# A change to a kernel

A Trainium2 kernel in raw Bass. Each change is traced through the code before it is run; then its result is given, and at the end why.

## The inputs

From the reference program:

~~~python
kernel_name = 'mk_gps_d1_gnn_r8_c30f04'
~~~

The reference program's inputs, by name, type and shape:

~~~text
x: float32 [1250, 512]
src: int32 [20000]
dst: int32 [20000]
L0_gnn_eps: float32 []
L0_gnn_W1: float32 [512, 1024]
L0_gnn_b1: float32 [1024]
L0_gnn_g1: float32 [1024]
L0_gnn_be1: float32 [1024]
L0_gnn_W2: float32 [1024, 512]
L0_gnn_b2: float32 [512]
L0_gnn_g2: float32 [512]
L0_gnn_be2: float32 [512]
L0_mix_Wq: float32 [512, 512]
L0_mix_bq: float32 [512]
L0_mix_Wk: float32 [512, 512]
L0_mix_bk: float32 [512]
L0_mix_Wv: float32 [512, 512]
L0_mix_bv: float32 [512]
L0_mix_Wp: float32 [512, 512]
L0_mix_bp: float32 [512]
L0_ffn_hash_proj: float32 [4, 512, 64]
L0_ffn_W1: float32 [64, 512, 256]
L0_ffn_W2: float32 [64, 256, 512]
~~~

## The kernel

This version passes the check below. Parts that the changes do not touch are left out, as marked.

~~~python
import concourse.bass as bass
from concourse import mybir
from contextlib import ExitStack
import math
F32 = mybir.dt.float32
I32 = mybir.dt.int32
U32 = mybir.dt.uint32
BF16 = mybir.dt.bfloat16
F16 = mybir.dt.float16
F32R = mybir.dt.float32r
ALU = mybir.AluOpType
ACT = mybir.ActivationFunctionType
AX = mybir.AxisListType
N = 1250
NT = 10
D = 512
HID = 1024
NE = 20000
ET = 157
WIN = 28
WMAX, KSLOT = 44, 960
OHG = 4
SPREAD = 15
BATCH = [(0, 1), (1, 3), (3, 6), (6, 10)]
ROOTS = 2
NEWTON = 14
NX, NY = 6, 4
CH = [(0, 418), (418, 416), (834, 416)]
NEXP = 64
CAP = 156
FILL = 10
def rows(i):
    return min(128, N - 128 * i)
def window(t, m):
    a, b = 128 * t, min(128 * (t + m), NE)
    sigma = math.sqrt(128 * m) * N * max(a + b, 256) / (NE * NE)
    return 2 * math.ceil((N * (b * b - a * a) / (NE * NE) + 2 + 6 * sigma) / 2)
# ... lines 38 to 50 left out
GRP = edge_groups()
NG = len(GRP)
def front_schedule():
    due = []
    def at(t, *step):
        due.append((t, len(due), step))
# ... lines 57 to 134 left out
LATE = 3
GROUPS = [(0, 4), (4, 8), (8, NT)]
ARGMAX = [(0, 3), (3, 6), (6, 8), (8, NT)]
def route_order():
    order = [("lgp", i) for i in range(5)]
    for i in range(NT):
        order += [("lgp", i)] if i >= 5 else []
        order += [("lgt", i), ("lgc", i)]
        order += [("am", q) for q, (_, e) in enumerate(ARGMAX) if e == i + 1]
    for i in range(NT):
        order += [("rt", i), ("xac", i)]
    return order + [("pick",)]
def bank_plan(order):
    filled, plan = [0] * 8, {}
    def fill(key, *banks):
        for b in banks:
            filled[b] += 1
        plan[key] = [(b, filled[b]) for b in banks]
# ... lines 153 to 193 left out
    for key in keys:
        fill(key, nb % 8)
        nb += 1
    for key in ("below0", "below1", "slots", "most"):
        fill(key, nb % 8)
        nb += 1
# ... lines 200 to 205 left out
def expert_order():
    order = [("tr", 0)]
    for r in range(32):
        order += [("tr", r + 1)] if r + 1 < 32 else []
        order.append(("up", r))
        order += [("down", r - 1)] if r >= 2 else []
        order.append(("hid", r))
        order += [("down", 0)] if r == 0 else []
    return order + [("down", 31)]
def eviction_order():
    order = expert_order()
    for r in range(32 - LATE, 31):
        order.remove(("down", r))
        order.insert(order.index(("hid", r + 1)) + 1, ("down", r))
    return order
def gnn_mix_moe(nc, x_in, edg_in, chk_in, wcol_in, low_in, w1g, w2g, wqkvp, hp_in, vec_in, brow_in, cst_in, we_in, out):
    xn_d = nc.dram_tensor("xn_rows", [N, D], F32, kind="Internal").ap()
    xx_d = nc.dram_tensor("xx_rows", [N, D], F32, kind="Internal").ap()
    y_d = nc.dram_tensor("y_rows", [2 * N, D], F32, kind="Internal").ap()
    with ExitStack() as ctx:
        def sb(name, shape, dt=F32):
            return ctx.enter_context(nc.sbuf_tensor(name, shape, dt))
        def sem(name):
            return ctx.enter_context(nc.semaphore("s_" + name))
        mm, transpose = nc.tensor.matmul, nc.tensor.transpose
        V, A, G = nc.vector, nc.scalar, nc.gpsimd
        SPLIT, END = 20240, 44204
        cuts = [0, 5000, 10000, SPLIT, 27896, 32896, 36992, END]
        with ExitStack() as names:
            ROUND = [names.enter_context(nc.sbuf_tensor(f"ROUND_{q}", [128, cuts[q + 1] - cuts[q]], F32R))
# ... lines 236 to 238 left out
        def big(first, size):
            return BIG1[:, first:first + size] if first < SPLIT else BIG2[:, first - SPLIT:first - SPLIT + size]
        def rounded(first, size):
            q = max(k for k in range(len(ROUND)) if cuts[k] <= first)
            return ROUND[q][:, first - cuts[q]:first - cuts[q] + size]
        def by(ap, k):
            return ap.rearrange("p (k n) -> p k n", k=k)
        XA = sb("XA", [128, NT, D])
        CST = sb("CST", [128, 743])
        VEC = sb("VEC", [128, 45])
        XG4 = sb("XG4", [128, D])
        KSUM = sb("KSUM", [128, D])
        KVB = sb("KVB", [128, 4, 128])
        KSB = sb("KSB", [128, 4, 128])
        EXTRA = sb("EXTRA", [128, 4096])
        KS32 = by(EXTRA[:, 2048:2176], 4)
        EDG = by(EXTRA[:, 2176:2176 + 2 * ET].bitcast(I32), 2)
        LOROW = sb("LOROW", [1, NG], I32)
        FLAG = sb("FLAG", [1, 4])
        FLAGI = sb("FLAGI", [1, 4], I32)
        EST = sb("EST", [128, 4])
        DC = sb("DC", [128, 2])
        IC = sb("IC", [128, 2], I32)
        ST = sb("ST", [128, NT, 6])
        MV = sb("MV", [128, NT, 2])
        RR = sb("RR", [128, NT])
        NM = sb("NM", [128, NT])
        RP1 = sb("RP1", [128, NT])
        BST = sb("BST", [128, 2, 3, 6])
        BMV = sb("BMV", [128, 2, 8])
        NEG1 = sb("NEG1", [128, 1])
        BQ1 = sb("BQ1", [128, 4])
        OPE = sb("OPE", [128, 1])
        EPS = sb("EPS", [128, 1])
        TRIB = sb("TRIB", [128, 128], BF16)
        ONEB = sb("ONEB", [128, 128], BF16)
        TIDX = sb("TIDX", [128, 32], I32)
        SCIDX = sb("SCIDX", [128, 32], I32)
        PS = ctx.enter_context(nc.psum_tensor("PS", [128, 8, 512], F32))
        IDN = CST[:, 0:128]
        TRI = CST[:, 128:256]
        IOTA = CST[:, 256:544]
        BD = CST[:, 544:672]
        VAL = CST[:, 672:682]
        AID = CST[:, 682:702]
        ONE = CST[:, 742:743]
# ... lines 285 to 288 left out
        XT, HTL, HTH = by(big(XT0, 5000), 4), by(rounded(XT0, 5000), 4), by(rounded(XT0 + 5000, 5000), 4)
        HTHf = HTH.bitcast(F32)
        XN, XNL, XNH = by(big(XN0, 5120), NT), by(rounded(XN0, 5120), NT), by(rounded(XN0 + 5120, 5120), NT)
        XNHf, XNLf = XNH.bitcast(F32), XNL.bitcast(F32)
        AT16 = by(big(AT0, 6250).bitcast(F16), NT)
        ATR = [rounded(AT0 + 6400 + 418 * s, 418) for s in range(3)]
        QT = by(big(QT0, 5000), 4)
        QZL, QZH = by(rounded(QT0, 5000), 4), by(rounded(RW0, 5000), 4)
        QZHf = QZH.bitcast(F32)
        GTS = by(big(KK0, 2048), 4)
        TMP = by(big(TM0, 2048), 4)
        WV = by(big(TM0, 2048), 4)
        WK, WQ = by(big(RW0, 2048), 4), by(big(RW0 + 2048, 2048), 4)
        PHI = [TMP[:, 0, :], TMP[:, 2, :], big(KK0, 512), big(KK0 + 512, 512)]
        BK, BP = big(BR0, 512), KSB[:, :, :].rearrange("p r e -> p (r e)")
        KEYOH = by(big(XT0 + 5000, OHG * KSLOT // 2).bitcast(F16), OHG)
        SRCOH = big(XT0 + 7240, OHG * 256).bitcast(F16).rearrange("p (g m w) -> p g m w", g=OHG, m=4)
        KEYF, SMF, NSM = (big(XT0 + 8264 + ET * q, ET) for q in range(3))
        IOTA16 = big(XT0 + 5000 + OHG * KSLOT // 2, NT * WMAX // 2).bitcast(F16)
        DIF = by(big(XT0 + 8884, 512).bitcast(F16), 8)
        WP = by(big(OH0, 2048), 4)
        CHK, WCOL = by(big(QT0 + 4100, 2 * ET).bitcast(I32), 2), big(QT0 + 4100 + 3 * ET, ET)
        NWV = by(big(QT0 + 4900, 16), 4)
        SELB = big(XT0 + 9868, 128)
        KBI, REL, ORD = (big(XT0 + 9396 + ET * q, ET) for q in range(3))
        FRWi = big(QT0 + 4100 + 2 * ET, ET)[0:1, :].bitcast(I32)
        ZR = [XG4[:, 0:418], KVB[:, :, :].rearrange("p r e -> p (r e)")[:, 0:418], XG4[:, 0:418]]
        ML, MH = by(rounded(AT0, 2048), 4), by(rounded(AT0 + 2048, 2048), 4)
# ... lines 317 to 327 left out
        HPX = by(big(XT0 + 5000, 1028), 4)
        HP = HPX[:, :, 0:256]
        ZERO = KVB[:, :, :].rearrange("p r e -> p (r e)")
        XNF = XN
        GXW = big(TM0, 512)
        OHW = big(TM0 + 512, 256)
        IOTAW = IOTA[:, 0:250]
        TM2 = by(big(41088, 2048), 4)
        RB = big(43136, 1024)
        RT = big(XT0, 4608)
        LG = big(41232, 2560).rearrange("p (a e) -> p a e", a=4 * NT)
        WIN1, WIN2 = (big(43792 + 160 * q, 160).rearrange("p (i a b) -> p i a b", i=NT, a=4) for q in range(2))
        IOTB, REV = big(44112, 32).bitcast(BF16), big(44144, 32).bitcast(BF16)
        AHL = big(44176, 20).bitcast(BF16)
        AHI, ALO = AHL[:, 0:20], AHL[:, 20:40]
        S1 = big(18316, 1924)
        off = [0]
        def scr(n):
            off[0] += n
            return S1[:, off[0] - n:off[0]]
        IOTAQ = scr(64).bitcast(F16)
        BEFORE = scr(16).rearrange("p (a b) -> p a b", a=4)
        SAME = scr(20)
        MX, IR, RANK = scr(40), scr(40), scr(40)
        PICK = scr(80).rearrange("p (i k h) -> p i k h", i=NT, k=2)
        REST = scr(20)
        SEL = scr(10).bitcast(BF16)
        SELI, ODDI = scr(20).bitcast(I32), scr(20).bitcast(I32)
        ODD, SIGN, BASE, PAIR = scr(20), scr(20), scr(20), scr(20)
        RAW, POSf, QS = scr(20), scr(20), scr(20)
        NM2, RSTD, VHX, SQX = scr(NT), scr(32), scr(32), scr(32)
        BSX = scr(12).rearrange("p (j a) -> p j a", j=2)
        MVX = scr(4).rearrange("p (j a) -> p j a", j=2)
        SHX, NWT = scr(2).bitcast(I32), scr(2)
        FIRST = scr(1)
        QP = scr(10).bitcast(F16)
        OHS = scr(320).bitcast(BF16).rearrange("p (i e) -> p i e", i=NT)
        EQB = scr(768).bitcast(BF16).rearrange("p (a e) -> p a e", e=NEXP)
        OHE = RT[:, 0:640].bitcast(BF16).rearrange("p (i k e) -> p i k e", i=NT, k=2)
        PRD = RT[:, 640:1920].rearrange("p (i k e) -> p i k e", i=NT, k=2)
        LQ = RT[:, 1920:3200].bitcast(BF16).rearrange("p (a q) -> p a q", a=20)
        RP, RPH, RPL = (RT[:, 3200 + 320 * q:3520 + 320 * q].bitcast(BF16).rearrange("p (a r) -> p a r", a=20)
                        for q in range(3))
        VIDX = RT[:, 4200:4264].rearrange("p (a r) -> p a r", a=2)
        XG = [TM2[:, 0, :], TM2[:, 1, :], TM2[:, 2, :], XG4[:, :], big(4608, D), big(5120, D)]
        HG = S1[:, 900:1412].rearrange("p (s d) -> p s d", s=2)
        SQUARE = S1[:, 1412:1924]
        HT = TM2[:, 3, :].rearrange("p (s d) -> p s d", s=2)
        XTT = [a[:, :, :].rearrange("p r e -> p (r e)") for a in (KSB, KVB)]
        YS = [RB[:, 0:512], RB[:, 512:1024], KSUM[:, :], big(4096, D)]
        YL = big(20240, 10240).rearrange("p (i a d) -> p i a d", i=NT, a=2)
        HOT = by(rounded(KK0, 1250 * LATE), LATE)
        YHI, YLO = (by(rounded(36992 + 512 * LATE * q, 512 * LATE), LATE) for q in range(2))
        LTK, LTQ = big(36992 + 1024 * LATE, LATE), by(big(36992 + 1025 * LATE, 5 * LATE), LATE)
# ... lines 382 to 386 left out
        NR = len(ring)
        NPR = NR // 2
        HALVED = [NPR, 31]
        def slot(e):
            return e if e < NR else slot(2 * ((e - NR) // 2) + (e - NR) % 2)
# ... lines 392 to 394 left out
        def at_of(key):
            return plan[key][0]
# ... lines 397 to 408 left out
        (s_pool, s_key, s_dif, s_oh, s_soa, s_sod, s_koh, s_st, s_sq, s_rr, s_xn, s_xh, s_xl, s_res0, s_ke,
         s_phi, s_ksum, s_g, s_ope, s_qe, s_q, s_atr, s_agg, s_hth, s_htl, s_qz, s_qzl,
         s_kvt, s_mh) = (
            sem(n) for n in ("pool", "key", "dif", "oh", "soa", "sod", "koh", "st", "sq", "rr", "xn", "xh", "xl", "res0",
                             "ke", "phi", "ksum", "g", "ope", "qe", "q", "atr",
                             "agg", "hth", "htl", "qz", "qzl", "kvt", "mh"))
        s_hot, s_xz, s_nwt = sem("hot"), sem("xz"), sem("nwt")
        (s_link, s_w1h, s_w1s, s_w2s, s_nv, s_ns, s_nb, s_relu, s_h1h, s_h1s, s_xst, s_rstd, s_nm, s_sel, s_par, s_lgz, s_ohs, s_lq,
         s_tidx, s_res, s_most) = (
            sem(n) for n in ("link", "w1h", "w1s", "w2s", "nv", "ns", "nb", "relu", "h1h", "h1s", "xst", "rstd", "nm", "sel",
                             "par", "lgz", "ohs", "lq", "tidx", "res", "most"))
        fu = {n: sem("fu_" + n) for n in
              ("load", "idx", "w", "row", "xt", "xc", "up", "gelu", "down", "yc", "sc", "xg", "ys", "hid", "dve", "tab", "end", "nrm", "fin", "drop", "dy")}
        ra = {n: sem("ra_" + n) for n in ("one", "sum", "end", "x", "t", "u", "s")}
        ra.update({n: fu[n] for n in ("idx", "row", "dve")})
        M2 = CAP - 64
        EX = big(20240, 2048)
# ... lines 426 to 431 left out
        XRAW = big(26660, D)[0:M2, :]
        DROP, DIDX = big(27172, 20), big(27192, 20).bitcast(I32)
        IT, IS = big(26640, 1)[0:M2, :].bitcast(I32), big(26641, 1)[0:M2, :].bitcast(I32)
        DSTC, SRCC = EDG[:, 1, :], EDG[:, 0, :]
        NKEY = {"key": 1, "bad": 2, "flag": 3}
        TILES = [0] + [t + m for t, m, _ in GRP]
        SRC_ON_ACT = [g % 3 != 0 for g in range(NG)]
        def stored(sems, last, n):
            return [(sems[q % n], 16 * (q // n + 1)) for q in range(max(0, last - n + 1), last + 1)]
        LAST = [(31 - LATE - q) // NY + 1 for q in range(NY)]
        def conv_free(j):
            if j % NT == NT - 1:
                b, use = plan["agg", j // NT][3]
                return full[b], use
            return s_agg, (j // NT) * (NT - 1) + j % NT + 1
        def end_of_experts(eng):
            b, use = at_of(("down", 31))
            eng.wait_ge(full[b], use)
            for sm, value in stored(sd_ys, 31 - LATE, NY):
                eng.wait_ge(sm, value)
        def tensor(pe):
            def products(o, ah, al, bh, bl, first, last):
                mm(o, ah, bh, start=first, stop=False)
                mm(o, ah, bl, start=False, stop=False)
                return mm(o, al, bh, start=False, stop=last)
            def bank(key):
                b, use = at_of(key)
                if use > 1:
                    pe.wait_ge(moved[b], use - 1)
                return b, use
            for step in order:
# ... lines 463 to 584 left out
                elif kind == "wide":
                    pe.wait_ge(s_key, NKEY["flag"])
                    far = pe.value_load(FLAGI[0:1, 0:1], min_val=0, max_val=2000)
                    with pe.If(far >= WIN):
                        wide_pe(pe)
                elif kind == "m":
# ... lines 591 to 618 left out
            def rows_of_x(f):
                pe.wait_ge(s_res0, NT)
                for g, (a, e) in enumerate(GROUPS):
                    b, use = bank(("xat", f, g))
                    for i in range(a, e):
                        ins = transpose(PS[:, b, 128 * (i - a):128 * (i - a) + rows(i)], XA[0:rows(i), i, 128 * f:128 * f + 128],
                                        IDN[0:rows(i), 0:rows(i)])
                    ins.then_inc(full[b], 1)
# ... lines 627 to 693 left out
            ins.then_inc(full[b], 1)
            b, use = at_of("most")
            pe.wait_ge(moved[b], use - 1)
            pe.wait_ge(s_most, 1)
# ... lines 698 to 702 left out
            for step in ro:
                kind, r, (b, use) = step[0], step[1], at_of(step)
                s = r % 2
                pe.wait_ge(moved[b], use - 1)
                if kind == "tr":
                    pe.wait_ge(sd_xg[r % NX], 16 * (r // NX + 1))
                    for k in range(4):
                        ins = transpose(PS[:, b, 128 * k:128 * k + 128], XG[r % NX][:, 128 * k:128 * k + 128], IDN)
                elif kind == "up":
                    bt, ut = at_of(("tr", r))
                    pe.wait_ge(moved[bt], ut)
                    if r in HALVED:
                        pe.wait_ge(sd_half, 32 * (HALVED.index(r) + 1))
                    else:
                        pe.wait_ge(sd_we[r % NPR], 32 * (r // NPR + 1))
                    for k in range(4):
                        for j in range(2):
                            buf = ring[slot(2 * r + j)]
                            ins = mm(PS[64 * j:64 * j + 64, b, 0:256], XTT[s][:, 128 * k + 64 * j:128 * k + 64 * j + 64],
                                     buf[:, 256 * k:256 * k + 256], start=(k == 0), stop=(k == 3))
                elif kind == "hid":
                    bu, uu = at_of(("up", r))
                    pe.wait_ge(moved[bu], uu)
                    for f2 in range(2):
                        ins = transpose(PS[:, b, 128 * f2:128 * f2 + 128], HG[:, s, 128 * f2:128 * f2 + 128], IDN)
                else:
                    bh, uh = at_of(("hid", r))
                    pe.wait_ge(moved[bh], uh)
                    if r in HALVED:
                        pe.wait_ge(sd_we[r % NPR], 32 * (r // NPR + 1))
                    for f2 in range(2):
                        for j in range(2):
                            buf = ring[slot(2 * r + j)]
                            ins = mm(PS[64 * j:64 * j + 64, b, :], HT[:, s, 128 * f2 + 64 * j:128 * f2 + 64 * j + 64],
                                     buf[:, 1024 + 512 * f2:1024 + 512 * f2 + 512], start=(f2 == 0), stop=(f2 == 1))
                ins.then_inc(full[b], 1)
            pe.wait_ge(s_res, 1)
            most = pe.value_load(FLAGI[0:1, 1:2], min_val=0, max_val=2 * N)
            with pe.If(most >= 64):
                end_of_experts(pe)
                full_pe(pe)
            for i in range(NT + 1):
                for j, ts in ((i, range(LATE - 1)), (i - 1, range(LATE - 1, LATE))):
                    if 0 <= j < NT:
                        n, (b, use) = rows(j), at_of(("fin", j))
                        for t in ts:
                            if t == 0 and j < 8:
                                pe.wait_ge(moved[b], use - 1)
                            elif t == 0:
                                pe.wait_ge(s_res, 1 + j - 8 + 1)
                            if j == 0:
                                pe.wait_ge(s_hot, t + 1)
                                bd, ud = at_of(("down", 32 - LATE + t))
                                pe.wait_ge(moved[bd], ud)
                            mm(PS[0:n, b, :], HOT[:, t, 128 * j:128 * j + n], YHI[:, t, :], start=(t == 0), stop=False)
                            ins = mm(PS[0:n, b, :], HOT[:, t, 128 * j:128 * j + n], YLO[:, t, :], start=False,
                                     stop=(t == LATE - 1))
                        if j < i:
                            ins.then_inc(full[b], 1)
        def vector(dve):
            done = [0]
            def link(ins):
                done[0] += 1
                ins.then_inc(s_link, 1)
                dve.wait_ge(s_link, done[0])
            KBIi, SMIi = KBI.bitcast(I32), ORD.bitcast(I32)
            dve.wait_ge(sd_cst, 16)
            V.tensor_copy(IOTA16[:, 0:288], IOTA)
            V.tensor_scalar(IOTA16[:, 288:NT * WMAX], IOTA[:, 0:NT * WMAX - 288], 288.0, None, ALU.add).then_inc(s_oh, 1)
            dve.wait_ge(s_pool, 1)
            for step in order:
                kind = step[0]
                if kind == "prep" and step[1] == 0:
                    dve.wait_ge(sd_edg, 48)
                    V.tensor_scalar(KBIi, SRCC, 7, None, ALU.arith_shift_right)
                    V.tensor_tensor(REL, DSTC, CHK[:, 1, :], ALU.subtract)
                    link(V.tensor_scalar(SMIi, SRCC, 127, None, ALU.bitwise_and))
# ... lines 780 to 936 left out
                elif kind == "widev":
                    dve.wait_ge(s_key, NKEY["flag"])
                    dve.wait_ge(s_htl, 12)
                    far = dve.value_load(FLAGI[0:1, 0:1], min_val=0, max_val=2000)
                    with dve.If(far >= WIN):
                        wide_dve(dve)
                elif kind == "ml":
# ... lines 944 to 955 left out
            def residual(i):
                n, (b, use) = rows(i), at_of(("p", i))
                dve.wait_ge(moved[b], use)
                V.scalar_tensor_tensor(XA[0:n, i, :], XA[0:n, i, :], NM[0:n, i:i + 1], BP[0:n, :], ALU.add,
                                       ALU.add).then_inc(s_res0, 1)
# ... lines 961 to 991 left out
            def add_x(f):
                for g, (a, e) in enumerate(GROUPS):
                    o, w = 128 * a, min(128 * e, N) - 128 * a
                    b, use = at_of(("xat", f, g))
                    dve.wait_ge(full[b], use)
                    dve.wait_ge(s_relu, 9 + f if f < 3 else 12 + g)
                    V.tensor_tensor(H2[:, f, o:o + w], H2[:, f, o:o + w], PS[:, b, 0:w], ALU.add).then_inc(moved[b], 1)
# ... lines 999 to 1091 left out
            V.tensor_scalar(TIDX[:, :], SCIDX[:, :], 1, None, ALU.arith_shift_right).then_inc(s_tidx, 1)
            b, use = at_of("most")
            dve.wait_ge(full[b], use)
            V.tensor_reduce(FLAG[0:1, 1:2], PS[0:1, b, 0:128], AX.X, ALU.max).then_inc(moved[b], 1)
# ... lines 1096 to 1106 left out
                    ins = V.scalar_tensor_tensor(y, NWT, 1.5, y, ALU.subtract, ALU.mult)
                    if q < 2:
                        link(ins)
                ins.then_inc(s_rstd, 1)
            root(0)
            for step in eviction_order():
                kind, r, (b, use) = step[0], step[1], at_of(step)
                if kind == "hid":
                    dve.wait_ge(full[b], use)
                    if r >= 2:
                        bd, ud = at_of(("down", r - 2))
                        dve.wait_ge(full[bd], ud)
                    V.tensor_copy(HT[:, r % 2, :], PS[:, b, 0:256]).then_inc(moved[b], 1)
                    if r % 2 == 1 and r // 2 + 1 < 16:
                        root(r // 2 + 1)
                elif kind == "down":
                    dve.wait_ge(full[b], use)
                    t = r - (32 - LATE)
                    if r >= NY:
                        dve.wait_ge(sd_ys[r % NY], 16 * min(r // NY, LAST[r % NY]))
                    if t >= 0:
                        link(V.tensor_tensor(YS[r % NY], PS[:, b, :], XG[r % NX], ALU.add))
                        link(V.tensor_scalar(YHI[:, t, :], YS[r % NY], 0.5, None, ALU.mult))
                        V.scalar_tensor_tensor(YLO[:, t, :], YS[r % NY], 0.5, YHI.bitcast(F32)[:, t, :], ALU.mult,
                                               ALU.subtract).then_inc(moved[b], 1)
                    else:
                        V.tensor_tensor(YS[r % NY], PS[:, b, :], XG[r % NX], ALU.add).then_inc(moved[b], 1)
                    if r == 31 - 2 * LATE:
                        link(V.tensor_copy(LTK, TIDX[:, 32 - LATE:32]))
                        link(V.scalar_tensor_tensor(LTQ, IOTA[:, 0:5].unsqueeze(1).broadcast_to([128, LATE, 5]), -250.0,
                                                    LTK.unsqueeze(2).broadcast_to([128, LATE, 5]), ALU.mult, ALU.add))
                    if 32 - 2 * LATE <= r < 32 - LATE:
                        t = r - (32 - 2 * LATE)
                        V.tensor_tensor(HOT[:, t, :].rearrange("p (q w) -> p q w", q=5),
                                        IOTA[:, 0:250].unsqueeze(1).broadcast_to([128, 5, 250]),
                                        LTQ[:, t, :].unsqueeze(2).broadcast_to([128, 5, 250]), ALU.is_equal).then_inc(s_hot, 1)
            dve.wait_ge(s_res, 1)
            most = dve.value_load(FLAGI[0:1, 1:2], min_val=0, max_val=2 * N)
            with dve.If(most >= 64):
                end_of_experts(dve)
                full_dve(dve)
            dve.wait_ge(s_nm, NT)
            link(V.tensor_scalar(NM2, NM[:, :], -2.0, None, ALU.mult))
            for i in range(NT + 1):
                if i < NT:
                    n = rows(i)
                    dve.wait_ge(sd_row[i], 32)
                    done[0] += 1
                    V.scalar_tensor_tensor(YL[0:n, i, 0, :], YL[0:n, i, 0, :], NM2[0:n, i:i + 1], YL[0:n, i, 1, :], ALU.add,
                                           ALU.add).then_inc(s_link, 1)
                if i > 0:
                    n, (b, use) = rows(i - 1), at_of(("fin", i - 1))
                    y = YL[0:n, i - 1, 0, :]
                    dve.wait_ge(full[b], use)
                    dve.wait_ge(s_link, done[0] - (1 if i < NT else 0))
                    V.scalar_tensor_tensor(y, y, 0.5, PS[0:n, b, :], ALU.mult, ALU.add).then_inc(s_res, 1)
        def scalar(act):
            act.dma_start(CST[:, :], cst_in[:, 0:743]).then_inc(sd_cst, 16)
            act.dma_start(WK, wqkvp[0].rearrange("(k p) n -> p k n", p=128)).then_inc(sd_w["k"], 16)
            act.dma_start(VEC[:, :], vec_in[:, :]).then_inc(sd_vec, 16)
            act.dma_start(BK, brow_in[:, 0:512]).then_inc(sd_brow, 16)
            act.dma_start(BP, brow_in[:, 512:1024]).then_inc(sd_brow, 16)
            act.dma_start(SELB, cst_in[:, 743:871]).then_inc(sd_brow, 16)
            act.dma_start(WQ, wqkvp[2].rearrange("(k p) n -> p k n", p=128)).then_inc(sd_w["q"], 16)
            act.dma_start(WP, wqkvp[3].rearrange("(k p) n -> p k n", p=128)).then_inc(sd_w["p"], 16)
            for step in order:
                kind = step[0]
                if kind == "sq":
                    q = slice(*BATCH[step[1]])
                    act.wait_ge(s_st, BATCH[step[1]][1])
                    if step[1] == 0:
                        act.wait_ge(s_pool, 2)
                    A.activation(RR[:, q], MV[:, q, 1], ACT.Sqrt, bias=EPS[:, 0:1]).then_inc(s_sq, 1)
                elif kind == "xn":
                    i, n = step[1], rows(step[1])
                    act.wait_ge(s_rr, 1 + sum(i >= b for _, b in BATCH[:-1]))
                    A.activation(XN[0:n, i, :], XA[0:n, i, :], ACT.Identity, bias=NM[0:n, i:i + 1],
# ... lines 1184 to 1266 left out
            def norm(t, m, buf):
                act.wait_ge(s_nv, t + 1)
                A.activation(m[:, 3:4], m[:, 2:3], ACT.Sqrt).then_inc(s_ns, 1)
                act.wait_ge(s_nb, t + 1)
                for a, e in GROUPS if t == 11 else [(0, NT)]:
                    part = buf[:, 128 * a:min(128 * e, N)]
                    A.activation(part, part, ACT.Relu, bias=m[:, 7:8], scale=m[:, 5:6]).then_inc(s_relu, 1)
# ... lines 1274 to 1298 left out
                    act.wait_ge(full[b], use)
                    A.copy(NM[0:n, i:i + 1], PS[0:n, b, 256:257]).then_inc(s_nm, 1)
                    A.copy(LG[0:n, 4 * i:4 * i + 4, :].rearrange("p h e -> p (h e)"), PS[0:n, b, 0:256]).then_inc(moved[b], 1)
                elif kind == "xac":
                    i, n, (b, use) = step[1], rows(step[1]), at_of(("rt", step[1]))
                    act.wait_ge(full[b], use)
                    act.wait_ge(s_nm, NT)
                    A.activation(XA[0:n, i, :], PS[0:n, b, :], ACT.Identity, bias=NM[0:n, i:i + 1]).then_inc(moved[b], 1)
                    act.wait_ge(moved[b], use)
                    act.dma_start(xx_d[128 * i:128 * i + n, :], XA[0:n, i, :]).then_inc(sd_xx[i // 4], 16)
            A.activation(FIRST, EPS[:, 0:1], ACT.Gelu)
            def squares(r):
                act.wait_ge(sd_xg[r % NX], 16 * (r // NX + 1))
                if r:
                    act.wait_ge(s_xst, r)
                A.activation(SQUARE, XG[r % NX], ACT.Square, accum_out=SQX[:, r:r + 1]).then_inc(s_xst, 1)
            squares(0)
            squares(1)
            for step in ro:
                kind, r, (b, use) = step[0], step[1], at_of(step)
                s = r % 2
                if kind == "tr":
                    act.wait_ge(full[b], use)
                    if r >= 2:
                        bu, uu = at_of(("up", r - 2))
                        act.wait_ge(full[bu], uu)
                    A.copy(XTT[s][:, :], PS[:, b, :]).then_inc(moved[b], 1)
                elif kind == "up":
                    act.wait_ge(full[b], use)
                    if r >= 2:
                        bh, uh = at_of(("hid", r - 2))
                        act.wait_ge(full[bh], uh)
                    act.wait_ge(s_rstd, r // 2 + 1)
                    A.activation(HG[:, s, :], PS[:, b, 0:256], ACT.Gelu, scale=RSTD[:, r:r + 1]).then_inc(moved[b], 1)
                    if r + 2 < 32:
                        squares(r + 2)
            act.wait_ge(s_res, 1)
            most = act.value_load(FLAGI[0:1, 1:2], min_val=0, max_val=2 * N)
            with act.If(most >= 64):
                end_of_experts(act)
                full_act(act)
            for i in range(NT):
                n = rows(i)
                act.wait_ge(s_res, 1 + i + 1)
                act.dma_start(out[128 * i:128 * i + n, :], YL[0:n, i, 0, :]).then_inc(sd_out, 16)
            for g, (i, e) in enumerate(GROUPS):
                act.wait_ge(sd_xx[g], 16 * (e - i))
            act.wait_ge(sd_yz, 16 * 20)
            act.wait_ge(sd_out, 16 * NT)
        def gpsimd(pool):
            G.memset(MV[:, :, :], 1.0).then_inc(s_pool, 1)
            G.memset(big(AT0, 6250), 0.0)
            G.memset(NEG1[:, :], -1.0)
            G.memset(NWV[:, 2, :], 1.5)
            G.memset(EPS[:, :], 1e-5).then_inc(s_pool, 1)
            G.memset(ONEB[:, :], 1.0).then_inc(s_pool, 1)
            G.memset(KVB[:, 0, :], 1.0).then_inc(s_pool, 1)
            for step in order:
                kind = step[0]
                if kind == "phi":
                    i, n = step[1], rows(step[1])
                    u = PHI[i % 4][0:n, :]
                    pool.wait_ge(s_phi, i + 1)
                    if i == 0:
                        G.tensor_copy(KSUM[:, :], u).then_inc(s_ksum, 1)
                    else:
                        pool.wait_ge(s_ksum, i)
                        G.tensor_tensor(KSUM[0:n, :], KSUM[0:n, :], u, ALU.add).then_inc(s_ksum, 1)
                elif kind == "nwt":
                    q, w = slice(*BATCH[step[1]]), BATCH[step[1]][1] - BATCH[step[1]][0]
                    v, t, half, y = NWV[:, 0, 0:w], NWV[:, 1, 0:w], NWV[:, 2, 0:w], RR[:, q]
                    done = NEWTON * (step[1] - ROOTS)
                    def newton(ins):
                        nonlocal done
                        done += 1
                        ins.then_inc(s_nwt, 1)
                        pool.wait_ge(s_nwt, done)
                    pool.wait_ge(s_st, BATCH[step[1]][1])
                    newton(G.tensor_scalar(v, MV[:, q, 1], 0.5, 0.5e-5, ALU.mult, ALU.add))
                    newton(G.tensor_scalar(y.bitcast(I32), v.bitcast(I32), -0.5, float(0x5f3759df - 2 ** 22), ALU.mult, ALU.add))
# ... lines 1379 to 1383 left out
                elif kind == "wide":
                    pool.wait_ge(s_key, NKEY["flag"])
                    far = pool.value_load(FLAGI[0:1, 0:1], min_val=0, max_val=2000)
                    with pool.If(far >= WIN):
                        wide_pool(pool)
            b, use = at_of(("m", 3))
            pool.wait_ge(full[b], use)
            G.memset(ZERO, 0.0).then_inc(s_pool, 1)
            G.memset(XG4[:, 128:512], 0.0)
            G.memset(XG4[:, 0:128], 1.0 / D).then_inc(s_pool, 1)
            b, use = at_of(("h1", 7, 2))
            pool.wait_ge(full[b], use)
            G.memset(HPX[:, :, 256:257], -1.0 / D).then_inc(s_pool, 1)
            def gather_pair(r):
                G.indirect_dma_start(out=XG[r % NX], out_offset=None, in_=xx_d[:, :],
                                     in_offset=bass.IndirectOffsetOnAxis(ap=TIDX[:, r:r + 1], axis=0),
                                     bounds_check=N - 1, oob_is_err=False).then_inc(sd_xg[r % NX], 16)
            def scatter_pair(r):
                b, use = at_of(("down", r))
                pool.wait_ge(moved[b], use)
                G.indirect_dma_start(out=y_d[:, :], out_offset=bass.IndirectOffsetOnAxis(ap=SCIDX[:, r:r + 1], axis=0),
                                     in_=YS[r % NY], in_offset=None, bounds_check=2 * N - 1,
                                     oob_is_err=False).then_inc(sd_ys[r % NY], 16)
            step = [0]
            def chain(ins):
                step[0] += 1
                ins.then_inc(s_par, 1)
                pool.wait_ge(s_par, step[0])
            pool.wait_ge(s_sel, 4)
            chain(G.tensor_copy(ODD, ODDI))
            chain(G.tensor_scalar(SIGN, ODD, -2.0, 1.0, ALU.mult, ALU.add))
            chain(G.tensor_tensor(BASE, SAME, SIGN, ALU.mult))
            chain(G.tensor_tensor(BASE, BASE, ODD, ALU.subtract))
            pool.wait_ge(s_sel, 5)
            chain(G.tensor_tensor(RPH, RP, AHI.unsqueeze(2).broadcast_to([128, 20, 32]), ALU.mult))
            chain(G.tensor_tensor(RPL, RP, ALO.unsqueeze(2).broadcast_to([128, 20, 32]), ALU.mult))
            pool.wait_ge(s_tidx, 1)
            for g, (i, e) in enumerate(GROUPS):
                pool.wait_ge(sd_xx[g], 16 * (e - i))
            b, use = at_of("slots")
            pool.wait_ge(full[b], use)
            for r in range(NX):
                gather_pair(r)
            b, use = at_of("slots")
            pool.wait_ge(moved[b], use)
            pool.wait_ge(sd_yz, 16 * 20)
            for r in range(32):
                if r + NX < 32:
                    b, use = at_of(("down", r))
                    pool.wait_ge(moved[b], use)
                    late = r + NX - (32 - LATE)
                    if late >= 0:
                        G.memset(XG[r % NX], 0.0).then_inc(s_xz, 1)
                        pool.wait_ge(s_xz, late + 1)
                    gather_pair(r + NX)
                if r != 1 and r - 1 <= 31 - LATE:
                    scatter_pair(max(r - 1, 0))
            pool.wait_ge(s_res, 1)
            most = pool.value_load(FLAGI[0:1, 1:2], min_val=0, max_val=2 * N)
            with pool.If(most >= 64):
                end_of_experts(pool)
                full_pool(pool)
        def sync(sp):
            def load_expert(e):
                sp.dma_start(ring[slot(e)], we_in[e]).then_inc(sd_we[e // 2 % NPR], 16)
            def load_half(e, h):
                sp.dma_start(ring[slot(e)][:, 1024 * h:1024 * h + 1024],
                             we_in[e][:, 1024 * h:1024 * h + 1024]).then_inc(sd_we[e // 2 % NPR] if h else sd_half, 16)
            sp.dma_start(EDG[:, :, :], edg_in.rearrange("p (a t) -> p a t", a=2)).then_inc(sd_edg, 16)
            sp.dma_start(WCOL, wcol_in[:, :]).then_inc(sd_edg, 16)
            sp.dma_start(CHK[:, 0:2, :], chk_in.rearrange("p (a t) -> p a t", a=2)).then_inc(sd_edg, 16)
            for i in range(NT):
                n = rows(i)
                sp.dma_start(XA[0:n, i, :], x_in[128 * i:128 * i + n, :]).then_inc(sd_row[i], 16)
                if i == 2:
                    sp.dma_start(LOROW[:, :], low_in[:, 0:NG]).then_inc(sd_edg, 16)
                    sp.dma_start(FRWi, low_in[:, NG:NG + ET]).then_inc(sd_edg, 16)
            sp.wait_ge(s_q, 12)
            sp.dma_start(WV, wqkvp[1].rearrange("(k p) n -> p k n", p=128)).then_inc(sd_w["v"], 16)
            sp.wait_ge(s_key, NKEY["flag"])
            for b, use in plan["agg", 2]:
                sp.wait_ge(full[b], use)
            far = sp.value_load(FLAGI[0:1, 0:1], min_val=0, max_val=2000)
            with sp.If(far >= WIN):
                wide_sp(sp)
            sp.dma_start(big(XN0, 4096), w1g[:, :]).then_inc(sd_w1, 16)
            b, use = at_of(("kvt",))
            sp.wait_ge(full[b], use)
            for t in range(4):
                if t == 2:
                    for e in range(NR - 2, NR):
                        load_expert(e)
                    b, use = at_of(("p", NT - 1))
                    sp.wait_ge(full[b], use)
                sp.dma_start(W2[t], w2g.rearrange("(k p) (t n) -> t p k n", p=128, t=4)[t]).then_inc(sd_w2[t // 2], 16)
            sp.wait_ge(s_pool, 5)
            for i in range(20):
                n = min(128, 2 * N - 128 * i)
                sp.dma_start(y_d[128 * i:128 * i + n, :], ZERO[0:n, :]).then_inc(sd_yz, 16)
            b, use = at_of(("h1", 7, 2))
            sp.wait_ge(full[b], use)
            sp.dma_start(HP, hp_in.rearrange("(k p) n -> p k n", p=128)).then_inc(sd_hp, 16)
            for e in range(4):
                load_expert(e)
            for t in range(4):
                b, use = at_of(("h2", t, 2))
                sp.wait_ge(full[b], use)
                load_expert(4 + t)
            for e in range(8, NR - 6):
                load_expert(e)
            for q in range(2):
                sp.wait_ge(sd_xx[q], 64)
                load_expert(NR - 6 + q)
            sp.wait_ge(sd_xg[0], 16)
            for e in range(NR - 4, NR - 2):
                load_expert(e)
            for r in range(NPR, 32):
                if r == NPR:
                    b, use = at_of(("up", 0))
                    sp.wait_ge(full[b], use)
                    load_half(2 * r, 0)
                    load_half(2 * r + 1, 0)
                b, use = at_of(("down", r - NPR))
                sp.wait_ge(full[b], use)
                if r in HALVED:
                    for h in range(0 if r > NPR else 1, 2):
                        load_half(2 * r, h)
                        load_half(2 * r + 1, h)
                else:
                    load_expert(2 * r)
                    load_expert(2 * r + 1)
            sp.wait_ge(s_res, 1)
            most = sp.value_load(FLAGI[0:1, 1:2], min_val=0, max_val=2 * N)
            with sp.If(most >= 64):
                end_of_experts(sp)
                full_sp(sp)
            for sm, value in stored(sd_ys, 31 - LATE, NY):
                sp.wait_ge(sm, value)
            for i in range(NT):
                n = rows(i)
                sp.dma_start(YL[0:n, i, :, :], yv[128 * i:128 * i + n, :, :]).then_inc(sd_row[i], 16)
        def wide_dve(eng):
            n = [0]
            def link(ins):
                n[0] += 1
                ins.then_inc(ra["dve"], 1)
                eng.wait_ge(ra["dve"], n[0])
            for i in range(NT):
                m = rows(i)
                V.tensor_tensor(XNF[0:m, i, :], XNLf[0:m, i, :], XNHf[0:m, i, :], ALU.add).then_inc(ra["x"], 1)
            for i in range(NT):
                m = rows(i)
                pv = PS[:, 4 + i % 2, :].rearrange("p (k n) -> p k n", k=4)[:, :, 0:m]
                eng.wait_ge(ra["t"], i + 1)
                V.tensor_scalar(XT[:, :, 128 * i:128 * i + m], pv, OPE[:, 0:1], None, ALU.mult).then_inc(ra["u"], 1)
            eng.wait_ge(ra["u"], NT)
            with eng.Fori(0, ET) as i:
                n[0] = 0
                link(V.tensor_copy(DC[:, 0:1], DSTC[:, bass.ds(i, 1)]))
                V.tensor_copy(IC[:, 0:1], SRCC[:, bass.ds(i, 1)]).then_inc(ra["idx"], 1)
                for q in range(5):
                    V.tensor_scalar(OHW[:, 0:250], IOTAW, DC[:, 0:1], None, ALU.is_equal).then_inc(ra["one"], 1)
                    link(V.tensor_scalar(DC[:, 0:1], DC[:, 0:1], -250.0, None, ALU.add))
                    eng.wait_ge(ra["sum"], q + 1)
                    if q == 4:
                        eng.sem_clear(ra["sum"])
                    win = XT[:, :, 250 * q:250 * q + 250].rearrange("p (b f) w -> p b f w", b=2)
                    add = PS[:, 4:6, 0:500].rearrange("p b (f w) -> p b f w", f=2)
                    link(V.tensor_tensor(win, add, win, ALU.add))
                eng.sem_clear(ra["dve"])
            n[0] = 0
            link(V.tensor_copy(HTH, XT))
            V.tensor_tensor(HTL, XT, HTHf, ALU.subtract).then_inc(ra["end"], 1)
            eng.sem_clear(ra["dve"])
        def wide_sp(eng):
            for i in range(NT):
                m = rows(i)
                eng.wait_ge(ra["x"], i + 1)
                eng.dma_start(xn_d[128 * i:128 * i + m, :], XNF[0:m, i, :]).then_inc(ra["s"], 16)
            eng.wait_ge(ra["s"], 16 * NT)
            eng.wait_ge(ra["end"], 1)
        def wide_pool(eng):
            eng.wait_ge(ra["s"], 16 * NT)
            with eng.Fori(0, ET):
                eng.wait_ge(ra["idx"], 1)
                eng.sem_clear(ra["idx"])
                G.indirect_dma_start(out=GXW, out_offset=None, in_=xn_d[:, :],
                                     in_offset=bass.IndirectOffsetOnAxis(ap=IC[:, 0:1], axis=0)).then_inc(fu["xg"], 16)
                eng.drain().then_inc(ra["row"], 1)
        def wide_pe(eng):
# ... lines 1574 to 1581 left out
            eng.wait_ge(ra["u"], NT)
            with eng.Fori(0, ET):
                eng.wait_ge(ra["row"], 1)
                eng.sem_clear(ra["row"])
# ... lines 1586 to 1594 left out
        def take(eng, name, value):
            eng.wait_ge(fu[name], value)
            eng.sem_clear(fu[name])
        def full_dve(eng):
            n = [0]
            def link(ins):
                n[0] += 1
                ins.then_inc(fu["dve"], 1)
                eng.wait_ge(fu["dve"], n[0])
            link(V.tensor_scalar(DROP, POSf, CAP - 0.5, 8192.0, ALU.is_lt, ALU.mult))
            V.scalar_tensor_tensor(DIDX, AID, -1.0, DROP, ALU.add, ALU.add).then_inc(fu["drop"], 1)
            link(V.tensor_scalar(QS, POSf, -64.0, None, ALU.add))
            link(V.tensor_tensor(L2, IOTA[:, 0:M2].unsqueeze(1).broadcast_to([128, 20, M2]),
                                 QS.unsqueeze(2).broadcast_to([128, 20, M2]), ALU.is_equal))
            link(V.tensor_tensor(R2F, IOTA[:, 0:NEXP].unsqueeze(1).broadcast_to([128, 20, NEXP]),
                                 SEL.unsqueeze(2).broadcast_to([128, 20, NEXP]), ALU.is_equal))
            link(V.tensor_tensor(R2F, R2F, AID.unsqueeze(2).broadcast_to([128, 20, NEXP]), ALU.mult))
            V.memset(DC[:, 0:1], 0.0).then_inc(fu["tab"], 1)
            take(eng, "up", 1)
            link(V.tensor_copy(V2, PS[0:M2, 0, 0:NEXP]))
            link(V.tensor_scalar(V3, V2, 1.0, -1.0, ALU.max, ALU.add))
            link(V.tensor_copy(T2, V3))
            link(V.tensor_scalar(T2, T2, 1, None, ALU.arith_shift_right))
            link(V.tensor_scalar(V3, V2, 0.5, 8192.0, ALU.is_lt, ALU.mult))
            link(V.scalar_tensor_tensor(V3, V2, -1.0, V3, ALU.add, ALU.add))
            link(V.tensor_copy(S2, V3))
            eng.sem_clear(fu["dve"])
            with eng.Fori(0, NEXP) as e:
                n[0] = 0
                link(V.tensor_copy(IT, T2[:, bass.ds(e, 1)]))
                link(V.tensor_copy(IS, S2[:, bass.ds(e, 1)]))
                eng.sem_clear(fu["dve"])
                V.memset(DC[:, 0:1], 0.0).then_inc(fu["load"], 1)
                V.memset(DC[:, 1:2], 0.0).then_inc(fu["idx"], 1)
                take(eng, "row", 1)
                n[0] = 0
                link(V.bn_stats(BSX[0:M2, 0, :], XG[0][0:M2, :]))
                link(V.bn_aggr(MVX[0:M2, 0, :], BSX[0:M2, 0, :]))
                v, y, sh, t = VHX[0:M2, 0:1], RSTD[0:M2, 0:1], SHX[0:M2, 0:1], NWT[0:M2, 0:1]
                link(V.tensor_scalar(v, MVX[0:M2, 0, 1:2], 1e-5, 0.5, ALU.add, ALU.mult))
                link(V.tensor_scalar(sh, v.bitcast(I32), 1, None, ALU.arith_shift_right))
                link(V.tensor_scalar(y.bitcast(I32), sh, -1.0, float(0x5f3759df - 2 ** 22 - 2 ** 31), ALU.mult, ALU.add))
                for q in range(3):
                    link(V.tensor_tensor(t, y, y, ALU.mult))
                    link(V.tensor_tensor(t, t, v, ALU.mult))
                    link(V.scalar_tensor_tensor(y, t, 1.5, y, ALU.subtract, ALU.mult))
                link(V.tensor_copy(XRAW, XG[0][0:M2, :]))
                eng.sem_clear(fu["dve"])
                V.tensor_scalar(XG[0][0:M2, :], XG[0][0:M2, :], y, None, ALU.mult).then_inc(fu["nrm"], 1)
                take(eng, "xt", 1)
                V.tensor_copy(XTT[0][:, :].rearrange("p (k n) -> p k n", k=4)[:, :, 0:M2],
                              PS[:, 0, :].rearrange("p (k n) -> p k n", k=4)[:, :, 0:M2]).then_inc(fu["xc"], 1)
                take(eng, "down", 1)
                V.tensor_tensor(YS[0][0:M2, :], PS[0:M2, 4, :], XRAW, ALU.add).then_inc(fu["yc"], 1)
                take(eng, "sc", 1)
            V.memset(DC[:, 0:1], 0.0).then_inc(fu["fin"], 1)
            V.memset(DC[:, 1:2], 0.0).then_inc(fu["end"], 1)
        def full_pool(eng):
            eng.wait_ge(fu["drop"], 1)
            eng.wait_ge(sd_xal, 32)
            for q in range(20):
                n = rows(q // 2)
                if q >= 8:
                    eng.wait_ge(fu["dy"], 16 * (q - 7))
                G.indirect_dma_start(out=y_d[:, :], out_offset=bass.IndirectOffsetOnAxis(ap=DIDX[0:n, q:q + 1], axis=0),
                                     in_=XA[0:n, q // 2, :], in_offset=None, bounds_check=2 * N - 1,
                                     oob_is_err=False).then_inc(fu["dy"], 16)
            with eng.Fori(0, NEXP):
                take(eng, "idx", 1)
                G.indirect_dma_start(out=XG[0][0:M2, :], out_offset=None, in_=xx_d[:, :],
                                     in_offset=bass.IndirectOffsetOnAxis(ap=IT, axis=0)).then_inc(fu["xg"], 16)
                eng.drain().then_inc(fu["row"], 1)
                take(eng, "yc", 1)
                G.indirect_dma_start(out=y_d[:, :], out_offset=bass.IndirectOffsetOnAxis(ap=IS, axis=0),
                                     in_=YS[0][0:M2, :], in_offset=None, bounds_check=2 * N - 1,
                                     oob_is_err=False).then_inc(fu["ys"], 16)
                eng.drain().then_inc(fu["sc"], 1)
        def full_sp(eng):
            for q in range(2):
                eng.dma_start(XA[:, 4 * q:4 * q + 4, :],
                              xx_d[512 * q:512 * q + 512, :].rearrange("(i p) d -> p i d", p=128)).then_inc(sd_xal, 16)
            with eng.Fori(0, NEXP) as e:
                take(eng, "load", 1)
                eng.dma_start(EX[:, :], we_in[bass.ds(e, 1), :, :].rearrange("a p n -> (a p) n")).then_inc(fu["w"], 16)
            take(eng, "end", 1)
            eng.wait_ge(fu["dy"], 16 * 20)
        def full_act(eng):
            with eng.Fori(0, NEXP):
                take(eng, "gelu", 1)
                A.activation(HT[:, 0, 0:2 * M2], PS[:, 2, 0:2 * M2], ACT.Gelu).then_inc(fu["hid"], 1)
        def full_pe(eng):
            take(eng, "tab", 1)
            for j in range(20):
                last = mm(PS[0:M2, 0, 0:NEXP], L2[:, j, :], R2F[:, j, :], start=(j == 0), stop=(j == 19))
            last.then_inc(fu["up"], 1)
            with eng.Fori(0, NEXP):
                take(eng, "nrm", 1)
                for k in range(4):
                    last = nc.tensor.transpose(PS[:, 0, 128 * k:128 * k + M2], XG[0][0:M2, 128 * k:128 * k + 128],
                                               IDN[0:M2, 0:M2])
                last.then_inc(fu["xt"], 1)
                take(eng, "xc", 1)
                take(eng, "w", 16)
                for f2 in range(2):
                    for k in range(4):
                        last = mm(PS[:, 2, M2 * f2:M2 * f2 + M2], EX[:, 256 * k + 128 * f2:256 * k + 128 * f2 + 128],
                                  XTT[0][:, 128 * k:128 * k + M2], start=(k == 0), stop=(k == 3))
                last.then_inc(fu["gelu"], 1)
                take(eng, "hid", 1)
                for f2 in range(2):
                    last = mm(PS[0:M2, 4, :], HT[:, 0, M2 * f2:M2 * f2 + M2],
                              EX[:, 1024 + 512 * f2:1024 + 512 * f2 + 512], start=(f2 == 0), stop=(f2 == 1))
                last.then_inc(fu["down"], 1)
            eng.wait_ge(fu["fin"], 1)
# ... lines 1709 to 1731 left out
def kernel(**inputs):
# ... lines 1733 to 1737 left out
    def tiles(a):
        return a.reshape(ET, 128).T
# ... lines 1740 to 1751 left out
    def cols(a):
        return a.reshape(-1, 128).T
# ... lines 1754 to 1771 left out
    for name, a in arrays.items():
        a = np.ascontiguousarray(a)
        ins[f"in_{name}"] = a
        args.append(nc.dram_tensor(f"in_{name}", a.shape, _mybir.dt.from_np(a.dtype), kind="ExternalInput").ap())
    out = nc.dram_tensor("out_0", (N, D), _mybir.dt.float32, kind="ExternalOutput").ap()
# ... lines 1777 to 1780 left out
~~~

## The check

Each version is built for the chip and then run in the instruction-level simulator with its race detector on. The run must end, and the outputs must be finite and agree with the reference within bounds. A version can fail by a data race, a semaphore race, a deadlock, NaN or inf, wrong values, a read of memory that it has not written, or a refusal by the build. The simulator fills memory that was never written with NaN and refuses most reads of bytes that still belong to an earlier tile. The race detector takes semaphore waits and drains, with what follows from them, as order. Queue order serves between TensorE's matmuls and transposes, except in the row-tile case below; on another engine it does not order a compute instruction's write after an earlier compute instruction's read, whatever the distance. It also counts as data races, when nothing orders them, two engines on one PSUM bank and 32-partition quadrant, reads included; two matmuls from different row tiles of one tiling mode into one bank and quadrant; and two Pool instructions in which different Q7 cores both read or both write the same 16 partitions, the cores being counted from each operand's start partition. A wait on an engine's compute instruction covers its earlier compute instructions. Most reads of SBUF or PSUM bytes last written under another tensor's name are refused, padding included.

## Change 1, to the kernel above

~~~diff
--- before.py
+++ after.py
@@ -738,7 +738,7 @@
                 ins.then_inc(full[b], 1)
             pe.wait_ge(s_res, 1)
             most = pe.value_load(FLAGI[0:1, 1:2], min_val=0, max_val=2 * N)
-            with pe.If(most >= 64):
+            with pe.If(most >= 1):
                 end_of_experts(pe)
                 full_pe(pe)
             for i in range(NT + 1):
@@ -1142,7 +1142,7 @@
                                         LTQ[:, t, :].unsqueeze(2).broadcast_to([128, 5, 250]), ALU.is_equal).then_inc(s_hot, 1)
             dve.wait_ge(s_res, 1)
             most = dve.value_load(FLAGI[0:1, 1:2], min_val=0, max_val=2 * N)
-            with dve.If(most >= 64):
+            with dve.If(most >= 1):
                 end_of_experts(dve)
                 full_dve(dve)
             dve.wait_ge(s_nm, NT)
@@ -1334,7 +1334,7 @@
                         squares(r + 2)
             act.wait_ge(s_res, 1)
             most = act.value_load(FLAGI[0:1, 1:2], min_val=0, max_val=2 * N)
-            with act.If(most >= 64):
+            with act.If(most >= 1):
                 end_of_experts(act)
                 full_act(act)
             for i in range(NT):
@@ -1440,7 +1440,7 @@
                     scatter_pair(max(r - 1, 0))
             pool.wait_ge(s_res, 1)
             most = pool.value_load(FLAGI[0:1, 1:2], min_val=0, max_val=2 * N)
-            with pool.If(most >= 64):
+            with pool.If(most >= 1):
                 end_of_experts(pool)
                 full_pool(pool)
         def sync(sp):
@@ -1514,7 +1514,7 @@
                     load_expert(2 * r + 1)
             sp.wait_ge(s_res, 1)
             most = sp.value_load(FLAGI[0:1, 1:2], min_val=0, max_val=2 * N)
-            with sp.If(most >= 64):
+            with sp.If(most >= 1):
                 end_of_experts(sp)
                 full_sp(sp)
             for sm, value in stored(sd_ys, 31 - LATE, NY):
@@ -1654,8 +1654,6 @@
             eng.wait_ge(sd_xal, 32)
             for q in range(20):
                 n = rows(q // 2)
-                if q >= 8:
-                    eng.wait_ge(fu["dy"], 16 * (q - 7))
                 G.indirect_dma_start(out=y_d[:, :], out_offset=bass.IndirectOffsetOnAxis(ap=DIDX[0:n, q:q + 1], axis=0),
                                      in_=XA[0:n, q // 2, :], in_offset=None, bounds_check=2 * N - 1,
                                      oob_is_err=False).then_inc(fu["dy"], 16)
~~~

### Trace

1. The hunks, in order.
 - PE, DVE, ACT, Pool and SP hunks: `most >= 64` becomes `most >= 1`. Each engine's `full_*` body is affected: PSUM banks 0, 2 and 4, `EX`, `XG[0]`, `YS[0]`, `XA` and the `fu` semaphores.
 - Last hunk: in `full_pool`, the wait on `fu["dy"]` for `q >= 8` is removed, leaving 20 scatters into `y_d` without a pause.

2. Do all five engines take the same branch? Each waits `s_res` ≥ 1 and loads `FLAGI[0:1, 1:2]` with the same threshold. The code that makes `most` is partly left out (`pick`). If it is the largest expert load, 2500 assignments over 64 experts give at least 40, so the branch is taken. If it were 0, all five would skip together. No engine is left alone.

3. What does the branch compute when loads stay below 64? `QS = POSf - 64` is negative, `L2` is all zero and `V2` is 0. Then `T2` = (max(0,1) - 1) >> 1 = 0, a legal gather row. `S2` = 0 - 1 + 8192 = 8191, beyond `2 * N - 1` = 2499, with `oob_is_err=False`. Nothing is stored. For positions 64 to 155 the path stores the proper extra rows. Values agree either way.

4. The removed wait. At q = 8 it asked for 16, at q = 19 for 192, with eight scatters able to add to one semaphore. DMA completions on one semaphore mix, so an intermediate value named no particular DMA. Does anything rely on it? Each q uses its own column `DIDX[0:n, q:q + 1]` and source `XA[0:n, q // 2, :]`, and nothing rewrites either before SP's wait for the total. `DROP` is 8192 where `POSf` < 155.5, so those indices leave the tensor; dropped ones name distinct assignments. The total is still awaited: `eng.wait_ge(fu["dy"], 16 * 20)` on SP precedes the `YL` loads. Exactly 20 increments of 16 reach 320.

5. Could 20 scatters overfill the Pool descriptor store? The Trainium skill warns of overflow of the 16 KiB carveout. Twenty times 128 rows is at most 2560 row descriptors per side, about 160 over each of 16 engines. At 16 bytes that is about 2.5 KiB per engine, far below 16 KiB; the size that this kernel gives its carveout is not in the printed lines.

6. Sources of the scatters. SP loads `XA[:, 0:8]` in two DMAs on `sd_xal`; Pool waits 32, the full total. Tiles 8 and 9 keep `xac` output. SP's reload follows `end_of_experts`, so weight readers in reused bytes have finished at `down` 31.

7. PE and banks. PE waits `tab`, which DVE raises after its evictions; bank 0 was last read by ACT's `tr` copy, which PE waited for before `up`, so it is free. ACT's last `up` read precedes `hid` 31 and so `down` 31. First trip: transposes to bank 0, `xt`, DVE copy, `xc`, bank 2, `gelu`, ACT, `hid`, bank 4, `down`, DVE. Trips 32 and 63 repeat it, and `fin` holds PE until DVE ends. No two engines meet on a bank.

8. Clears. `load` is cleared by SP before the `EX` DMA, whose `w` reaches PE, then `down`, DVE and the next increment. `idx` is cleared before `row`; `row` before the next `idx`. `fu["dve"]` is cleared only after its own link wait, and `n` restarts at 0. `w` gets 16 once per trip and is taken at 16. Each clear is ordered with the following increment.

9. Gather inside the loop: its own `fu["xg"]` is never awaited; `eng.drain().then_inc(fu["row"], 1)` stands between it and `bn_stats` on `XG[0]`. Does that drain cover the DMA? The Trainium skill treats a DMA's full semaphore count as the landing signal and says drain waits for engine idleness. The check takes drains as order, though without naming DMA data. This is the weakest printed order in the newly run path; the printed lines do not prove it broken under the check. `YS[0]` and `sc` hang on the same point.

10. Names and leftovers. `EX`, `XRAW` and `YL` are `big` views above `SPLIT`, written before reading. `L2`, `V2` and their kin have partly hidden definitions, yet each is written in `full_dve` first. `YHI` at 36992 lies above `YL`'s end, 30480, so the late results survive there. The Newton root flips sign three times from a negative seed and ends positive.

11. Weighing. The removed wait protects no data and the 320 total closes it. The forced path gives the same finite results. The riskiest access is `bn_stats` on `XG[0]`, closed by the drain that raises `row`, as the check counts drains. The forecast is a pass, with a data race at that drain as the main alternative.

Verdict before the run: it passes the check (chance of passing: 66 in 100).

### Result

The version passed the check.

## Why change 1 passed

A near version failed with a semaphore race:

~~~text
SemaphoreRace: Pool (I-728) waits for semaphore $239 s_fu_dy >= 16, which can be met by Pool (I-704) (incremented it to 16) and also by Pool (I-725) (incremented it to 128): on hardware the wait may pass after either.
~~~

From that version to this one:

~~~diff
--- before.py
+++ after.py
@@ -1655,6 +1655,4 @@
             for q in range(20):
                 n = rows(q // 2)
-                if q >= 8:
-                    eng.wait_ge(fu["dy"], 16 * (q - 7))
                 G.indirect_dma_start(out=y_d[:, :], out_offset=bass.IndirectOffsetOnAxis(ap=DIDX[0:n, q:q + 1], axis=0),
                                      in_=XA[0:n, q // 2, :], in_offset=None, bounds_check=2 * N - 1,
~~~

The riskiest line is the one now gone. With the threshold at 1, `full_pool` runs, which the near version's message confirms: Pool reached a wait on `s_fu_dy`. There, `eng.wait_ge(fu["dy"], 16 * (q - 7))` asked for 16 at q = 8, when eight scatters (q = 0 to 7) could all have added to one semaphore, 8 × 16 = 128. The message names those ends: I-704 brings it to 16, I-725 to 128. They are likely q = 0 and q = 7. The rule comes from the message: a wait that different increments can meet is a semaphore race, when an increment it did not count is ordered neither after the wait nor after the increments it counted. The Trainium skill agrees for DMAs sharing a semaphore, since their partial completions mix.

The two versions differ only in that wait. Without it, the remaining wait on the semaphore is SP's `eng.wait_ge(fu["dy"], 16 * 20)`, 320, which needs every one of the twenty increments and so is unambiguous. It stands before the `YL` loads of `y_d`. The pause guarded no bytes: each scatter reads its own `DIDX[0:n, q:q + 1]`, and its `XA` source is not rewritten afterwards. In the kernel before the change the same wait stood behind `most >= 64`, likely not taken on these inputs.

The trace in hindsight. The forecast was right. Step 4 decided it: eight scatters share the semaphore, an intermediate value names no DMA, and the 320 total remains. Its 16, 192 and 320 recount correctly, and eight increments give the message's 128.

Step 2's case split rested on the left-out `pick`; the near version's message settles that the branch is taken. Step 10 rested partly on left-out view definitions. Step 9's doubt, whether `eng.drain().then_inc(fu["row"], 1)` orders the gather before `bn_stats`, is settled for the checker by the pass. For a chip it stays open, because the Trainium skill names the DMA's full semaphore count as the landing signal. Step 11 ranked that drain as the riskiest access, while the near run failed at the wait of step 4.

To carry over. When several DMAs in flight add to one semaphore, check whether each wait asks for the total issued so far; a smaller value can fail to name a particular DMA when the increments beyond it are ordered neither after the wait nor after the counted ones. Before accepting a removed wait, find the later wait for the full total and check that no bytes were reused in between.
